# A change to a kernel

A Trainium2 kernel in raw Bass. Each change is traced through the code before it is run; then its result is given, and at the end why.

## The inputs

From the reference program:

~~~python
kernel_name = 'mk_decoder_postln_d2_seqx_r8_7c4b15'
~~~

The reference program's inputs, by name, type and shape:

~~~text
x: float32 [4, 256, 128]
ctx_1024: float32 [4, 256, 128]
L0_attn_W: float32 [128, 128]
L0_attn_ln_gamma: float32 [128]
L0_attn_ln_beta: float32 [128]
L0_attn_eta: float32 []
L0_attn_lam_logit: float32 []
L0_xattn_igate_kernel: float32 [384, 4]
L0_xattn_igate_bias: float32 [4]
L0_xattn_fgate_kernel: float32 [384, 4]
L0_xattn_fgate_bias: float32 [4]
L0_xattn_outnorm_scale: float32 [128]
L0_ffn_router_w: float32 [128, 14]
L0_ffn_w1: float32 [14, 128, 256]
L0_ffn_b1: float32 [14, 256]
L0_ffn_w2: float32 [14, 256, 128]
L0_ffn_b2: float32 [14, 128]
L1_attn_Wq: float32 [128, 128]
L1_attn_Wk: float32 [128, 128]
L1_attn_Wv: float32 [128, 128]
L1_attn_Wo: float32 [128, 128]
L1_attn_norm_w: float32 [16]
L1_xattn_Wq: float32 [128, 128]
L1_xattn_bq: float32 [128]
L1_xattn_Wk: float32 [128, 128]
L1_xattn_bk: float32 [128]
L1_xattn_Wv: float32 [128, 128]
L1_xattn_bv: float32 [128]
L1_xattn_Wo: float32 [128, 128]
L1_xattn_bo: float32 [128]
L1_ffn_w1_w: float32 [512, 128]
L1_ffn_w1_s: float32 [512]
L1_ffn_w2_w: float32 [512, 128]
L1_ffn_w2_s: float32 [512]
L1_ffn_h1_w: float32 [512, 512]
L1_ffn_h1_s: float32 [512]
L1_ffn_h2_w: float32 [512, 512]
L1_ffn_h2_s: float32 [512]
L1_ffn_w3_w: float32 [128, 512]
L1_ffn_w3_s: float32 [128]
~~~

## The kernel

This version passes the check below. Parts that the changes do not touch are left out, as marked.

~~~python
from contextlib import ExitStack
import numpy as np
import concourse.bass as bass
import concourse.mybir as mybir
F32 = mybir.dt.float32
BF16 = mybir.dt.bfloat16
I32 = mybir.dt.int32
U32 = mybir.dt.uint32
ALU = mybir.AluOpType
ACT = mybir.ActivationFunctionType
AX = mybir.AxisListType
P = 128
D = 128
NB = 4
S = 256
T = NB * S
NT = T // P
HALVES = S // P
DH = 8
# ... lines 20 to 24 left out
LH, LD = 8, 16
# ... lines 26 to 30 left out
def const_table():
# ... lines 32 to 34 left out
    parts = {
        "ident": (p == q),
        "bones": (p // DH == q // DH),
        "causal": np.concatenate([p <= q, np.ones((P, P)), p <= q], 1),
        "hm32": (p % 32 // DH == np.arange(32)[None, :] // DH),
        "pw": np.broadcast_to(t[None, :] + 1, (P, C)),
        "lag": np.broadcast_to(t[None, 1:], (P, C - 1)),
        "age": np.where(p % 32 < C, C - 1 - p % 32, 0),
        "hm4": (p // XD == np.arange(XH)[None, :]),
        "hm8": (p // LD == np.arange(LH)[None, :]),
        "first": np.broadcast_to(np.arange(E * NT)[None, :] % NT > 0, (P, E * NT)),
        "full": np.broadcast_to(P * np.arange(NT)[None, :], (P, NT)),
        "seg": np.broadcast_to(np.arange(NSEG)[None, :], (P, NSEG)),
        "rank": np.broadcast_to(E - np.arange(E)[None, :], (P, E)),
# ... lines 49 to 58 left out
def decoder(nc, x, ctx, xT_d, ctxT_d, consts, cbf, w, out, upto=99):
    es = ExitStack()
    with es:
        def sb(name, shape, dt=F32):
            return es.enter_context(nc.sbuf_tensor(name, shape, dt))
        def sem(name):
            return es.enter_context(nc.semaphore(name))
        cst = sb("cst", [P, NCONST])
        def K(name):
            a, b = CONST[name]
            return cst[:, a:b]
# ... lines 70 to 73 left out
        xT = sb("xT", [P, T])
        xN = sb("xN", [P, NT, D])
        zN = sb("zN", [P, NT, D])
        aN = sb("aN", [P, NT, D])
        bN = sb("bN", [P, NT, D])
# ... lines 79 to 81 left out
        ps = es.enter_context(nc.psum_tensor("ps", [P, 8, 512], F32))
# ... lines 83 to 92 left out
        ld_g0 = sem("ld_gamma_beta")
# ... lines 94 to 101 left out
        xt_ps = sem("xt_ps")
        xt_sb = sem("xt_sb")
# ... lines 104 to 108 left out
        g0 = sb("g0", [P, 2, D])
# ... lines 110 to 115 left out
        l1w = sb("l1w", [P, 4, D])
# ... lines 117 to 129 left out
        ys_scr = nc.dram_tensor("ys_scr", [NSEG * P, D], F32, kind="Internal").ap()
        u_scr = nc.dram_tensor("u_scr", [NB, S, D], F32, kind="Internal").ap()
        q_scr = nc.dram_tensor("q_scr", [2, NB, 3, AD, AH * S], BF16, kind="Internal").ap()
        block = es.enter_context(nc.Block())
        NPR = NB * NJ * (C - 1)
        work = sb("work", [P, 8 * T + 4 * NPR])
        kT = work[:, 0:T]
        kN = work[:, T:2 * T].rearrange("p (n d) -> p n d", d=D)
        kd = work[:, 2 * T:4 * T].rearrange("p (j d) -> p j d", d=D)
        X = work[:, 4 * T:6 * T].rearrange("p (v t) -> p v t", v=2)
        Uall = work[:, 6 * T:8 * T].rearrange("p (j d) -> p j d", d=D)
        prod = work[:, 8 * T:8 * T + 2 * NPR].rearrange("p (s c) -> p s c", s=2)
        tmp = work[:, 8 * T + 2 * NPR:]
        S4 = sb("S4", [P, NB, 32])
        pwt = sb("pwt", [P, 2 * C])
        sc = sb("sc", [P, 12])
        nbl = sb("nbl", [P, C - 1])
        npw = sb("npw", [P, C])
        kap = sb("kap", [P, NT * 16])
        Nn = arena[:, :].rearrange("p (l t) -> p l t", t=T)
        lam_e = sem("lam_e")
        lam_ln = sem("lam_ln")
        lam_dve = sem("lam_dve")
        lam_pw = sem("lam_pw")
# ... lines 154 to 159 stand in the diff
        pr_ok = sem("pair_products")
        n_ps = sem("n_ps")
        n_sb = sem("n_sb")
        x_ok = sem("x_ok")
        fs_ok = sem("early_substituted")
        fs_sb = sem("early_in_sbuf")
        fs_late = sem("late_substituted")
        pool_step = sem("pool_step")
        J_DVE = 7
        ch_u = sem("chain_u_ps")
        ch_us = sem("chain_u_sb")
        ch_s = sem("chain_s_ps")
        ch_ss = sem("chain_s_sb")
        u_out = sem("u_out")
        u_in = sem("u_in")
        vn_ps = sem("vn_ps")
        y_done = sem("y_done")
        N_LAGS = C - 1
        n_of = [NJ * NB // 2 * (C - d) for d in range(1, C)]
        def sync_program(e):
            e.dma_start(kT[:, :], xT_d).then_inc(ld_k, 16)
            e.dma_start(lamb[:, 0:1], w["lam_logit"].partition_broadcast(P)).then_inc(ld_lam, 16)
            e.dma_start(lamb[:, 1:2], w["eta"].partition_broadcast(P)).then_inc(ld_lam, 16)
            e.dma_start(cst[:, :], consts).then_inc(ld_c, 16)
# ... lines 184 to 187 left out
            e.dma_start(xN[:, :, :], x.rearrange("(n p) d -> p n d", p=P)).then_inc(ld_x, 16)
            e.dma_start(g0[:, 0, :], w["ln_gamma"].partition_broadcast(P)).then_inc(ld_g0, 16)
            e.dma_start(g0[:, 1, :], w["ln_beta"].partition_broadcast(P)).then_inc(ld_g0, 16)
# ... lines 191 to 200 left out
            e.dma_start(xs_scr.rearrange("(s p) d -> p s d", p=P),
                        zero[:, :].unsqueeze(1).broadcast_to([P, NSEG, D])).then_inc(ld_moe, 16)
# ... lines 203 to 207 left out
            for i, n in enumerate(("lqT", "lkT", "lvT", "loT")):
                e.dma_start(l1w[:, i, :], w[n]).then_inc(ld_l1, 16)
            e.dma_start(nrm[:, :], w["norm_w"].partition_broadcast(P)).then_inc(ld_l1, 16)
            for i, n in enumerate(("aWq", "aWk", "aWv", "aWo")):
                e.dma_start(axw[:, i, :], w[n]).then_inc(ld_l1, 16)
            e.dma_start(abq[:, :], w["abqk"]).then_inc(ld_l1, 16)
            for i, n in enumerate(("abv", "abo")):
# ... lines 215 to 229 left out
            e.dma_start(aN[:, :, :], u_scr.rearrange("b (n p) d -> p (b n) d", p=P)).then_inc(u_in, 16)
# ... lines 231 to 233 left out
        def done(ins, wait=True):
            steps["n"] += 1
            ins.then_inc(v, 1)
            if wait:
                nc.vector.wait_ge(v, steps["n"])
        def rsqrt(src, n):
            e = nc.vector
            done(e.tensor_scalar(rs_t[:, 0:n].bitcast(I32), src.bitcast(I32), 1, None, ALU.logical_shift_right))
            done(e.tensor_scalar(rs_y[:, 0:n].bitcast(I32), rs_t[:, 0:n].bitcast(I32), -1.0, 1597463007.0,
                                 ALU.mult, ALU.add))
            for _ in range(3):
                done(e.tensor_tensor(rs_t[:, 0:n], rs_y[:, 0:n], rs_y[:, 0:n], ALU.mult))
                done(e.scalar_tensor_tensor(rs_t[:, 0:n], rs_t[:, 0:n], -0.5, src, ALU.mult, ALU.mult))
                done(e.scalar_tensor_tensor(rs_y[:, 0:n], rs_t[:, 0:n], 1.5, rs_y[:, 0:n], ALU.add, ALU.mult))
        def norm_stats(src):
            e = nc.vector
            for n in range(NT):
                done(e.bn_stats(stats[:, n, :], src[:, n, :]), wait=(n == NT - 1))
            for n in range(NT):
                done(e.bn_aggr(mv[:, n, :], stats[:, n, :]), wait=(n == NT - 1))
            done(e.tensor_scalar(rs_v[:, 0:NT], mv[:, :, 1], LN_EPS, None, ALU.add))
            rsqrt(rs_v[:, 0:NT], NT)
        def layer_norm(src, dst, last_sem=None):
            norm_stats(src)
            for n in range(NT):
                i = nc.vector.tensor_scalar(dst[:, n, :], src[:, n, :], mv[:, n, 0:1], rs_y[:, n:n + 1],
                                            ALU.subtract, ALU.mult)
                if last_sem is None:
                    done(i, wait=(n == NT - 1))
# ... lines 263 to 265 left out
        def pe_turn(src, ready, base):
            k = turns["pe"]
            turns["pe"] += 1
            for n in range(NT):
                nc.tensor.wait_ge(ready, base + n + 1)
                if k and n == 0:
                    nc.tensor.wait_ge(xt_sb, 2 * k)
                nc.tensor.transpose(ps[:, 6 + n // 4, (n % 4) * P:(n % 4 + 1) * P], src[:, n, :],
                                    K("ident")).then_inc(xt_ps, 1)
        def act_turn(dst):
            k = turns["act"]
            turns["act"] += 1
            for h in range(2):
                nc.scalar.wait_ge(xt_ps, NT * k + 4 * (h + 1))
                nc.scalar.copy(dst[:, h * 512:(h + 1) * 512], ps[:, 6 + h, :]).then_inc(xt_sb, 1)
# ... lines 281 to 283 left out
        def substitute(e, count, base, rhs, scratch, j0, j1):
# ... lines 285 to 287 left out
            for s in range(C - 1):
                n = C - 1 - s
                pairs = bass.AP(arena, j0 * C + s + 1, [[(C - 1) * T, P], [S, NB], [C, nj], [T + 1, n]])
                for a in range(2):
                    t4 = scratch[:, a * NB * nj * n:(a + 1) * NB * nj * n].rearrange("p (b j t) -> p b j t", b=NB, j=nj)
                    if s:
                        e.wait_ge(count, n_done - 1)
                    e.tensor_tensor(t4, pairs, Xc[a][:, :, j0:j1, s:s + 1].broadcast_to([P, NB, nj, n]),
                                    ALU.mult).then_inc(count, 1)
                    n_done += 1
                for a in range(2):
                    t4 = scratch[:, a * NB * nj * n:(a + 1) * NB * nj * n].rearrange("p (b j t) -> p b j t", b=NB, j=nj)
                    e.wait_ge(count, n_done - 1)
                    row = Xc[a][:, :, j0:j1, s + 1:]
                    i = e.tensor_tensor(row, row, t4, ALU.add)
                    if s == C - 2 and a:
                        e_last = i
                    else:
                        i.then_inc(count, 1)
                        n_done += 1
            return e_last
        def pool_delta(e):
            e.memset(zero[:, :], 0.0).then_inc(zero_ok, 1)
            e.memset(S4[:, :, :], 0.0).then_inc(pool_init, 1)
            e.wait_ge(v_sb, 1)
# ... lines 313 to 318 stand in the diff
            e.wait_ge(lam_dve, 1)
            e.activation(sc[:, 3:4], sc[:, 0:1], ACT.Exp, scale=-1.0).then_inc(lam_e, 1)
            e.activation(sc[:, 4:5], lamb[:, 0:1], ACT.Exp, scale=-1.0).then_inc(lam_e, 1)
            e.wait_ge(lam_e, 1)
            e.activation(sc[:, 5:6], sc[:, 3:4], ACT.Ln, bias=1.0).then_inc(lam_ln, 1)
            e.wait_ge(lam_dve, 2)
            e.wait_ge(ld_c, 16)
            e.activation(pwt[:, :], cst[:, CONST["pw"][0]:CONST["age"][1]], ACT.Exp,
                         scale=sc[:, 6:7]).then_inc(lam_pw, 1)
            e.wait_ge(v_ps, 2)
            e.copy(chunks(X[:, 0, :], J_DVE, NJ), chunks(X_ps[0], J_DVE, NJ)).then_inc(v_sb, 1)
            e.wait_ge(scal_ok, 1)
            i = 0
            for lag in range(1, C):
                for h in range(2):
                    e.wait_ge(n_ps, i + 1)
                    dst = Nn[:, lag - 1, :].rearrange("p (c t) -> p c t", t=C)[:, 32 * h:32 * h + 32, lag:]
                    e.activation(dst, ps[:, 2 + i % 4, 0:n_of[lag - 1]].rearrange("p (c t) -> p c t", c=32),
                                 ACT.Copy, scale=nbl[:, lag - 1:lag]).then_inc(n_sb, 1)
                    i += 1
            e.wait_ge(ld_x, 16 * 5)
            for b in range(NB):
                q = slice(32 * b, 32 * b + C)
                e.activation(kd[q, :, :], kd[q, :, :], ACT.Tanh).then_inc(kd_tanh, 1)
            e.activation(kN[:, :, :], xN[:, :, :], ACT.Tanh).then_inc(tanh_k, 1)
            for b in range(NB):
                q = slice(32 * b, 32 * b + C)
                e.wait_ge(kd_tanh, b + 1)
                e.activation(kd[q, :, :], kd[q, :, :], ACT.Copy, scale=sc[q, 11:12]).then_inc(kd_ok, 1)
            e.wait_ge(fs_ok, 1)
            for a in range(2):
                e.copy(chunks(X[:, a, :], 0, J_DVE), chunks(X_ps[a], 0, J_DVE)).then_inc(fs_sb, 1)
        def dve_delta(e):
            e.wait_ge(ld_lam, 32)
            done(e.scalar_tensor_tensor(sc[:, 0:1], lamb[:, 0:1], -1.0, lamb[:, 0:1], ALU.mult, ALU.max), wait=False)
            done(e.tensor_scalar(sc[:, 1:2], lamb[:, 0:1], 0.0, None, ALU.min))
            e.nop().then_inc(lam_dve, 1)
            e.wait_ge(tanh_k, 1)
# ... lines 357 to 365 left out
            done(e.tensor_scalar(sc[:, 7:8], sc[:, 4:5], 1.0, None, ALU.add))
            done(e.reciprocal(sc[:, 8:9], sc[:, 7:8]))
            done(e.tensor_scalar(sc[:, 9:10], sc[:, 8:9], -1.0, 1.0, ALU.mult, ALU.add))
            done(e.tensor_scalar(sc[:, 9:10], sc[:, 9:10], lamb[:, 1:2], 1.0 / DH, ALU.mult, ALU.mult))
            done(e.tensor_scalar(sc[:, 10:11], sc[:, 9:10], -1.0, None, ALU.mult))
            e.wait_ge(lam_ln, 1)
            e.tensor_tensor(sc[:, 6:7], sc[:, 1:2], sc[:, 5:6], ALU.subtract).then_inc(lam_dve, 1)
            products(2)
            e.wait_ge(lam_pw, 1)
            done(e.tensor_scalar(nbl[:, :], pwt[:, C:2 * C - 1], sc[:, 10:11], None, ALU.mult))
            done(e.tensor_scalar(npw[:, :], pwt[:, 0:C], -1.0, None, ALU.mult))
            done(e.tensor_scalar(sc[:, 11:12], pwt[:, 2 * C - 1:2 * C], sc[:, 9:10], None, ALU.mult))
# ... lines 378 to 380 left out
            for dst, j0, j1 in ((X[:, 1, :], J_DVE, NJ), (X_ps[1], 0, J_DVE)):
                done(e.tensor_tensor(chunks(dst, j0, j1), chunks(kT, j0, j1),
                                     npw[:, :].unsqueeze(1).unsqueeze(1).broadcast_to([P, NB, j1 - j0, C]), ALU.mult))
# ... lines 384 to 388 left out
            for j in range(NJ):
# ... lines 390 to 395 left out
                done(e.tensor_tensor(t3, ps[:, 4:8, 0:32], K("hm32").unsqueeze(1).broadcast_to([P, NB, 32]), ALU.mult))
                e.scalar_tensor_tensor(S4[:, :, :], S4[:, :, :], pwt[:, C - 1:C], t3, ALU.mult, ALU.add).then_inc(ch_ss, 1)
        def pe_delta(e):
            e.wait_ge(tanh_k, 1)
# ... lines 400 to 405 left out
            for lag in range(1, C):
                e.wait_ge(pr_ok, lag)
                for h in range(2):
# ... lines 409 to 411 left out
                    e.matmul(ps[:, 2 + i % 4, 0:n], K("bones"), prod[:, lag % 2, h * n:(h + 1) * n],
# ... lines 413 to 415 left out
            for j in range(NJ):
# ... lines 417 to 420 left out
                for b in range(NB):
                    for g in range(4):
                        q = slice(32 * g, 32 * g + 32)
                        c0 = b * S + j * C
                        m = e.matmul(ps[32 * b:32 * b + C, g, 0:32], X[q, 0, c0:c0 + C], cst[q, CONST["ident"][0] + 32 * g:CONST["ident"][0] + 32 * g + 32],
                                     start=True, stop=(j == 0))
                if j:
                    e.wait_ge(ch_ss, j)
                    for g in range(4):
                        for b in range(NB):
                            q = slice(32 * g, 32 * g + 32)
                            c0 = b * S + j * C
                            m = e.matmul(ps[32 * b:32 * b + C, g, 0:32], X[q, 1, c0:c0 + C], S4[q, b, :],
                                         start=False, stop=True)
                m.then_inc(ch_u, 1)
                if j == NJ - 1:
                    break
                e.wait_ge(ch_us, j + 1)
                if j == 0:
                    e.wait_ge(kd_ok, NB)
                for b in range(NB):
                    q = slice(32 * b, 32 * b + C)
                    for g in range(4):
                        m = e.matmul(ps[32 * g:32 * g + 32, 4 + b, 0:32], kd[q, j, 32 * g:32 * g + 32],
                                     Uall[q, j, 32 * g:32 * g + 32], start=True, stop=True)
                m.then_inc(ch_s, 1)
            e.wait_ge(ch_us, NJ)
            for n in range(NT):
                m = e.matmul(ps[:, n // 4, (n % 4) * P:(n % 4 + 1) * P], kT[:, n * P:(n + 1) * P], W0[:, :],
# ... lines 450 to 460 stand in the diff
            e.wait_ge(vn_ps, 1)
            done(e.scalar_tensor_tensor(zN[:, :, :].rearrange("p n d -> p (n d)"),
                                        ps[:, 0:2, :].rearrange("p b c -> p (b c)"), 2.0,
# ... lines 464 to 471 stand in the diff
        LATE = {}
        def turn(n_before):
            def pe(e):
                pe_turn(xN, ln_out, NT * n_before)
            def act(e):
                act_turn(xT)
            phases["pe"].append(pe)
            phases["act"].append(act)
        turn(0)
        wgc = sb("wgc", [P, 2 * XH])
        gc = sb("gc", [P, NT, 2 * XH])
        gt = sb("gt", [P, NT, 2 * XH])
        nf = sb("nf", [P, NT, XH])
        af = sb("af", [P, NT, XH])
        lf = sb("lf", [P, HALVES, 16])
        gg = sb("gg", [P, HALVES, 16])
        cs = sb("cs", [P, HALVES, 16])
        enm = sb("enm", [P, HALVES, 16])
        gT = sb("gT", [16, S])
        mT = sb("mT", [16, 2, S])
        m3 = sb("m3", [96, S], BF16)
        mp = sb("mp", [16, 2, S], BF16)
        Qz = arena[:, 0:8 * T].rearrange("p (h t) -> p h t", t=T)
# ... lines 495 to 533 left out
        def dve_mlstm_gates(e):
            e.wait_ge(ld_w1, 80)
            e.tensor_tensor(wgc[:, :], wg[:, 1, :], wg[:, 2, :], ALU.add).then_inc(gate_w, 1)
            e.wait_ge(gate_c, 1)
            done(e.tensor_tensor(gc[:, :, :], ps[:, 5, 0:64].rearrange("p (n g) -> p n g", n=NT),
                                 wgb[:, :].unsqueeze(1).broadcast_to([P, NT, 2 * XH]), ALU.add))
        def dve_mlstm(e):
            e.wait_ge(xt_sb, 2)
            for h in range(XH):
                e.tensor_scalar(Qz[:, h, :], xT[:, :], K("hm4")[:, h:h + 1], None, ALU.mult).then_inc(qz_ok, 1)
            e.wait_ge(gate_x, 1)
            done(e.tensor_tensor(gt[:, :, :], ps[:, 4, 0:64].rearrange("p (n g) -> p n g", n=NT), gc[:, :, :], ALU.add))
            f = gt[:, :, XH:]
            done(e.tensor_scalar(nf[:, :, :], f, 0.0, None, ALU.min), wait=False)
# ... lines 548 to 567 left out
            done(e.tensor_tensor(mT[:, 1, :], mT[:, 1, :], mp[:, 0, :], ALU.subtract), wait=False)
# ... lines 569 to 571 left out
            e.tensor_tensor(enm[:, :, :], ps[:, 5, 256:288].rearrange("p (f k) -> p f k", f=HALVES), cs[:, :, :],
                            ALU.add).then_inc(em_in, 1)
# ... lines 574 to 580 left out
            def normalise(b):
# ... lines 582 to 586 left out
                done(e.tensor_scalar(nrm_a[:, :, 0:XH], nrm_a[:, :, 0:XH], 1e-6, None, ALU.add))
                done(e.reciprocal(nrm_s[:, :, 0:XH], nrm_a[:, :, 0:XH]))
                e.tensor_tensor(aN[:, 2 * b:2 * b + 2, :].rearrange("p f (h k) -> p f h k", k=XD), tt[:, :, :, 0:XD],
                                nrm_s[:, :, 0:XH].unsqueeze(3).broadcast_to([P, HALVES, XH, XD]), ALU.mult).then_inc(h_sb, 1)
# ... lines 591 to 597 left out
            g32 = aN[:, :, :].rearrange("p n (h k) -> p (n h) k", k=XD)
            b32 = bN[:, :, :].rearrange("p n (h k) -> p (n h) k", k=XD)
            G = NT * XH
            done(e.tensor_reduce(hs1[:, 0:G], g32, AX.X, ALU.add))
            done(e.tensor_scalar(hs1[:, 0:G], hs1[:, 0:G], 1.0 / XD, None, ALU.mult))
            done(e.tensor_tensor(g32, g32, hs1[:, 0:G].unsqueeze(2).broadcast_to([P, G, XD]), ALU.subtract))
            done(e.tensor_tensor(b32, g32, g32, ALU.mult))
            done(e.tensor_reduce(hs1[:, 0:G], b32, AX.X, ALU.add))
            done(e.tensor_scalar(rs_v[:, 0:G], hs1[:, 0:G], 1.0 / XD, LN_EPS, ALU.mult, ALU.add))
            rsqrt(rs_v[:, 0:G], G)
            done(e.tensor_tensor(g32, g32, rs_y[:, 0:G].unsqueeze(2).broadcast_to([P, G, XD]), ALU.mult))
            done(e.tensor_tensor(aN[:, :, :], aN[:, :, :], ons[:, :].unsqueeze(1).broadcast_to([P, NT, D]), ALU.mult))
            done(e.tensor_tensor(zN[:, :, :], aN[:, :, :], xN[:, :, :], ALU.add))
            layer_norm(zN, xN, ln_out)
        def act_mlstm(e):
# ... lines 613 to 618 left out
            def decays(k):
                b, h = divmod(k, XH)
# ... lines 621 to 625 left out
            def take_out(b):
# ... lines 627 to 629 left out
                e.copy(Oxs[:, :], ps[:, 4, :]).then_inc(o_sb, 1)
# ... lines 631 to 641 left out
        def pe_mlstm(e):
            e.wait_ge(xt_sb, 2)
            for n in range(NT):
                m = e.matmul(ps[:, 4, 8 * n:8 * n + 8], xT[:, n * P:(n + 1) * P], wg[:, 0, :], start=True, stop=True)
            m.then_inc(gate_x, 1)
            e.wait_ge(lf_ok, 1)
            e.matmul(ps[:, 4, 64:80], K("causal")[:, 0:P], lf[:, 0, :], start=True, stop=True)
            e.matmul(ps[:, 4, 80:96], K("causal")[:, P:2 * P], lf[:, 0, :], start=True, stop=False)
            e.matmul(ps[:, 4, 80:96], K("causal")[:, 0:P], lf[:, 1, :], start=False, stop=True).then_inc(cs_ps, 1)
            e.wait_ge(gg_ok, 1)
            e.transpose(ps[0:16, 5, 0:P], gg[:, 0, :], K("ident"))
            e.transpose(ps[0:16, 5, P:S], gg[:, 1, :], K("ident")).then_inc(gT_ps, 1)
            e.wait_ge(m_ok, 1)
            e.transpose(ps[:, 5, 256:272], mT[:, 0, 0:P], K("ident")[0:16, 0:16])
            e.transpose(ps[:, 5, 272:288], mT[:, 0, P:S], K("ident")[0:16, 0:16]).then_inc(mN_ps, 1)
            e.wait_ge(m3_ok, 1)
            e.wait_ge(qz_ok, XH)
            def logits(k):
                b, h = divmod(k, XH)
# ... lines 661 to 670 left out
                e.matmul(ps[:, 2 + k % 2, 0:S], ctxT[:, c0:c0 + P], Qz[:, h, c0:c0 + S], start=True, stop=True)
                e.matmul(ps[:, 2 + k % 2, S:384], ctxT[:, c0 + P:c0 + S], Qz[:, h, c0 + P:c0 + S],
                         start=True, stop=True).then_inc(s_ps, 1)
            def mix(u):
                b, g = divmod(u, XH // 2)
# ... lines 676 to 685 left out
            def to_tokens(b):
# ... lines 687 to 691 left out
                for f in range(HALVES):
                    for g in range(2):
                        i = 2 * f + g
                        m = e.transpose(ps[:, 5, i * P:(i + 1) * P], Oxs[:, g * S + f * P:g * S + (f + 1) * P], K("ident"))
# ... lines 696 to 761 left out
        def pool_moe(e):
            e.wait_ge(pos_ok, 1)
            e.wait_ge(ld_moe, 16 * 6)
            for n in range(NT):
                e.indirect_dma_start(xs_scr, bass.IndirectOffsetOnAxis(ap=pos[:, n:n + 1].bitcast(U32), axis=0),
                                     xN[:, n, :], None).then_inc(sorted_out, 16)
            LATE["pool_keys"](e)
            e.wait_ge(ys_out, 48)
            for n in range(NT):
                e.indirect_dma_start(aN[:, n, :], None, ys_scr,
                                     bass.IndirectOffsetOnAxis(ap=pos[:, n:n + 1].bitcast(U32), axis=0)).then_inc(y_in[n // 4], 16)
        def pe_moe(e):
            e.wait_ge(xt_sb, 4)
            e.wait_ge(ld_moe, 16 * 6)
            for n in range(NT):
                m = e.matmul(ps[:, 4, E * n:E * (n + 1)], xT[:, n * P:(n + 1) * P], wr[:, :], start=True, stop=True)
# ... lines 778 to 780 left out
            for c in range(2):
                m = e.matmul(ps[:, 5, c * NT * E:(c + 1) * NT * E], K("causal")[:, c * P:(c + 1) * P],
# ... lines 783 to 786 left out
            def turn_in(s):
# ... lines 788 to 791 left out
                e.transpose(ps[:, s % 2, 0:P], xs[:, s, :], K("ident")).then_inc(xt2_ps, 1)
# ... lines 793 to 817 left out
        def act_moe(e):
            e.wait_ge(dl_ok, 1)
            e.activation(bN[:, 0, 0:NT * E].rearrange("p (n e) -> p n e", e=E), dl[:, :, :], ACT.Exp).then_inc(ex_ok, 1)
# ... lines 821 to 829 left out
        def dve_moe(e):
            e.wait_ge(lg_ps, 1)
            lg = ps[:, 4, 0:NT * E].rearrange("p (n e) -> p n e", e=E)
            done(e.tensor_reduce(mx8[:, 0, :], lg, AX.X, ALU.max))
            e.tensor_tensor(dl[:, :, :], lg, mx8[:, 0, :].unsqueeze(2).broadcast_to([P, NT, E]), ALU.subtract).then_inc(dl_ok, 1)
            e.wait_ge(dl_ok, 1)
            done(e.tensor_scalar(oh[:, :, :], dl[:, :, :], 0.0, None, ALU.is_equal))
            done(e.tensor_tensor(oh[:, :, :], oh[:, :, :], K("rank").unsqueeze(1).broadcast_to([P, NT, E]), ALU.mult))
            done(e.tensor_reduce(mx8[:, 1, :], oh[:, :, :], AX.X, ALU.max))
            e.tensor_tensor(oh[:, :, :], oh[:, :, :], mx8[:, 1, :].unsqueeze(2).broadcast_to([P, NT, E]), ALU.is_equal).then_inc(oh_ok, 1)
            e.wait_ge(ex_ok, 1)
            done(e.tensor_reduce(mx8[:, 0, :], bN[:, 0, 0:NT * E].rearrange("p (n e) -> p n e", e=E), AX.X, ALU.add))
# ... lines 842 to 845 left out
            done(e.tensor_tensor_scan(cnt[:, 1].rearrange("p e n -> p (e n)"), K("first"), cnt[:, 0].rearrange("p e n -> p (e n)"),
                                      0.0, ALU.mult, ALU.add))
            g8 = big[:, 0:NT, :].rearrange("p n e -> p e n")
            done(e.tensor_tensor(g8, cnt[:, 1, :, NT - 1:NT].broadcast_to([P, E, NT]),
                                 K("full").unsqueeze(1).broadcast_to([P, E, NT]), ALU.is_gt))
            done(e.tensor_reduce(ne[:, 0, :], g8, AX.X, ALU.add))
            done(e.tensor_tensor_scan(ne[:, 1, :], K("causal")[:, P:P + E], ne[:, 0, :], 0.0, ALU.mult, ALU.add))
            done(e.tensor_tensor(ne[:, 2, :], ne[:, 1, :], ne[:, 0, :], ALU.subtract), wait=False)
            done(e.tensor_tensor(cnt[:, 2], cnt[:, 1], cnt[:, 0], ALU.subtract))
            done(e.scalar_tensor_tensor(cnt[:, 2], ne[:, 2, :].unsqueeze(2).broadcast_to([P, E, NT]), float(P), cnt[:, 2],
                                        ALU.mult, ALU.add))
            done(e.tensor_tensor(cnt[:, 3], rank, cnt[:, 2], ALU.add))
            done(e.tensor_tensor(cnt[:, 3], cnt[:, 3], oh[:, :, :].rearrange("p n e -> p e n"), ALU.mult))
            done(e.tensor_reduce(posf[:, :], cnt[:, 3].rearrange("p e n -> p n e"), AX.X, ALU.add))
            e.tensor_scalar(pos[:, :], posf[:, :], -1.0, None, ALU.add).then_inc(pos_ok, 1)
            done(e.tensor_tensor(big, ne[:, 1:2, :].broadcast_to([P, NSEG, E]), K("seg").unsqueeze(2).broadcast_to([P, NSEG, E]),
                                 ALU.is_le))
            done(e.tensor_reduce(eidf[:, :], big, AX.X, ALU.add))
# ... lines 864 to 874 left out
            for i in range(-1, NSEG + 2):
# ... lines 876 to 880 left out
                if 0 <= i - 2 < NSEG:
                    s = i - 2
                    e.wait_ge(y_ps, s + 1)
                    e.tensor_tensor(ys[:, s, :], ps[:, 6 + s % 2, 0:D],
                                    b2r[:, bass.ds(experts.pop(s), 1), :].rearrange("p o d -> p (o d)"), ALU.add).then_inc(ys_ok, 1)
            for n in range(NT):
                if n % 4 == 0:
                    e.wait_ge(y_in[n // 4], 64)
                done(e.scalar_tensor_tensor(zN[:, n, :], aN[:, n, :], mx8[:, 2, n:n + 1], xN[:, n, :], ALU.mult, ALU.add),
                     wait=(n == NT - 1))
            layer_norm(zN, xN, ln_out)
# ... lines 892 to 898 left out
        KTs = work[:, 0:T]
        Qs = work[:, T:2 * T]
        oT = work[:, 2 * T:3 * T]
        Vl = arena[:, 8 * T:10 * T].rearrange("p (n h k) -> p n h k", n=NT, h=LH)
        Osb = work[:, 8 * T:9 * T]
        CL = work[:, 3 * T:6 * T].rearrange("p (s c) -> p s c", s=8)
        lq_ps = sem("lq_ps")
        lv_ps = sem("lv_ps")
        lq_sb = sem("lq_sb")
        lk_sb = sem("lk_sb")
        lv_sb = sem("lv_sb")
        vl_one = sem("vl_one")
        lz_ok = sem("lz_ok")
        ls_ps = sem("ls_ps")
        lc_sb = sem("lc_sb")
        lo_ps = sem("lo_ps")
        lo_sb = sem("lo_sb")
        lt_ps = sem("lt_ps")
        lh_sb = sem("lh_sb")
        lm_ok = sem("linear_heads_mixed")
        ly_ps = sem("ly_ps")
        NLH = NB * LH
        def pool_linear(e):
# ... lines 922 to 944 stand in the diff
                         start=True, stop=True).then_inc(ls_ps, 1)
            def mix(u):
                b, g = divmod(u, LH // 4)
# ... lines 948 to 953 stand in the diff
                for i in range(4):
                    m = e.matmul(ps[32 * i:32 * i + 32, 4 + b % 2, g * S + P:(g + 1) * S], Vl[:, 2 * b + 1, 4 * g + i, :],
                                 CL[:, (4 * u + i) % 8, S:384], start=False, stop=True, skip_group_check=True)
# ... lines 957 to 962 stand in the diff
                    f, g = divmod(i, 2)
                    m = e.transpose(ps[:, 6 + b % 2, i * P:(i + 1) * P], Osb[:, (b % 2) * 512 + g * S + f * P:(b % 2) * 512 + g * S + (f + 1) * P],
                                    K("ident"))
# ... lines 966 to 971 stand in the diff
                    to_tokens(k // LH - 1)
            mix(NLH // 4 - 1)
            to_tokens(NB - 1)
        def pe_linear_out(e):
            e.wait_ge(xt_sb, 8)
            for n in range(NT):
                m = e.matmul(ps[:, 4 + n // 4, (n % 4) * P:(n % 4 + 1) * P], oT[:, n * P:(n + 1) * P], l1w[:, 3, :],
# ... lines 979 to 991 stand in the diff
                if b >= 2:
# ... lines 993 to 1001 stand in the diff
                su, ab = nrm_s[:, :, 0:LH], nrm_a[:, :, 0:LH]
                done(e.tensor_copy(su, tt[:, :, :, LD]))
                done(e.scalar_tensor_tensor(ab, su, -1.0, su, ALU.mult, ALU.max))
                done(e.tensor_scalar(ab, ab, 1.0, None, ALU.max))
                done(e.reciprocal(su, ab))
                e.tensor_tensor(aN[:, 2 * b:2 * b + 2, :].rearrange("p f (h k) -> p f h k", k=LD), tt[:, :, :, 0:LD],
                                su.unsqueeze(3).broadcast_to([P, HALVES, LH, LD]), ALU.mult).then_inc(lh_sb, 1)
            for k in range(NLH):
                e.wait_ge(ls_ps, k + 1)
# ... lines 1011 to 1016 stand in the diff
            e.wait_ge(lh_sb, NB)
            g16 = aN[:, :, :].rearrange("p n (h k) -> p (n h) k", k=LD)
            b16 = bN[:, :, :].rearrange("p n (h k) -> p (n h) k", k=LD)
            G = NT * LH
            done(e.tensor_tensor(b16, g16, g16, ALU.mult))
            done(e.tensor_reduce(hs1[:, 0:G], b16, AX.X, ALU.add))
            done(e.tensor_scalar(rs_v[:, 0:G], hs1[:, 0:G], 1.0 / LD, LN_EPS, ALU.mult, ALU.add))
            rsqrt(rs_v[:, 0:G], G)
            done(e.tensor_tensor(g16, g16, rs_y[:, 0:G].unsqueeze(2).broadcast_to([P, G, LD]), ALU.mult))
            done(e.tensor_tensor(g16, g16, nrm[:, :].unsqueeze(1).broadcast_to([P, G, LD]), ALU.mult))
            e.nop().then_inc(lm_ok, NT)
            e.wait_ge(ly_ps, 1)
            done(e.tensor_tensor(zN[:, :, :], ps[:, 4:6, :].rearrange("p b (n d) -> p (b n) d", d=D), xN[:, :, :], ALU.add))
            layer_norm(zN, xN, ln_out)
        def turn_heads(ready):
            phases["pe"].append(lambda e: pe_turn(aN, ready, 0))
            phases["act"].append(lambda e: act_turn(oT))
        if upto >= 3:
            phases["pool"].append(pool_linear)
            phases["act"].append(act_linear)
            phases["dve"].append(dve_linear)
            phases["pe"].append(pe_linear)
            turn_heads(lm_ok)
# ... lines 1040 to 1103 left out
                    break
                j.then_inc(kstep, 1)
                e.wait_ge(kstep, n + 1)
                e.tensor_tensor(kr, kf if i == 0 else kr, kp[:, i, :], ALU.subtract).then_inc(kstep, 1)
                e.wait_ge(kstep, n + 2)
                n += 2
            e.wait_ge(kp_out, 16 * NB)
            e.memset(Qs_raw[2], 0.0).then_inc(slot_clear, 1)
            e.memset(Ks_raw[1], ONES).then_inc(slot_clear, 1)
        def sync_keys(e):
            e.wait_ge(kp_ok, 1)
            for b in range(NB):
                e.dma_start(q_scr[1, b].rearrange("c d (h t) -> (d h) c t", t=S),
                            kp[:, :, b * S:(b + 1) * S]).then_inc(kp_out, 16)
        def pool_softmax(e):
            e.wait_ge(lo_ps, NLH // 4)
            e.memset(Ks_raw[0], ONES).then_inc(slot_clear, 1)
            e.memset(Qs_raw[0], 0.0).then_inc(slot_clear, 1)
            e.memset(Vx[:, :, :, AD:], 1.0).then_inc(vx_one, 1)
            e.memset(Qs_raw[1], 0.0).then_inc(slot_clear, 1)
            e.memset(Ks_raw[2], ONES).then_inc(slot_clear, 1)
        def pe_values(e):
            for n in range(NT):
                m = e.matmul(ps[:, 2 + n // 4, (n % 4) * P:(n % 4 + 1) * P], ctxT[:, n * P:(n + 1) * P], axw[:, 2, :],
# ... lines 1128 to 1135 stand in the diff
            def score(s):
                b, r = divmod(s, NSJ)
                f, hp = divmod(r, AH // 2)
                if s >= 2:
                    e.wait_ge(as_used, s - 1)
                for h in range(2):
                    m = e.matmul(ps[:, s % 2, h * S:(h + 1) * S], Qt[b % NSLOT][0:NR, 2 * hp + h, f * P:(f + 1) * P],
                                 Kt[b % NSLOT][0:NR, 2 * hp + h, :], start=True, stop=True)
                m.then_inc(as_ps, 1)
            def turn_max(b):
                e.wait_ge(as_used, NSJ * (b + 1))
                if b >= 2:
                    e.wait_ge(ah_sb, b - 1)
                e.transpose(ps[0:32, 6, 0:P], mS[:, b % 2, :], K("ident")).then_inc(am_ps, 1)
            def logits(t):
                b, h = divmod(t, AH)
                if t >= 2:
                    e.wait_ge(ap_sb, t - 1)
                if h == 0:
                    e.wait_ge(am_row[b % 2], 48 * (b // 2 + 1))
                for f in range(HALVES):
                    m = e.matmul(ps[:, 2 + t % 2, f * S:(f + 1) * S], Kt[b % NSLOT][:, h, f * P:(f + 1) * P], Qt[b % NSLOT][:, h, :],
                                 start=True, stop=True)
                m.then_inc(at_ps, 1)
            def mix(u):
                b, g = divmod(u, AH // 4)
# ... lines 1162 to 1169 left out
            def to_tokens(b):
# ... lines 1171 to 1174 left out
                for i in range(8):
                    f, g = divmod(i, 4)
                    m = e.transpose(ps[:, 6 + f, g * P:(g + 1) * P], Ox[:, g * S + f * P:g * S + (f + 1) * P], K("ident"))
# ... lines 1178 to 1195 left out
        def pe_softmax_out(e):
            e.wait_ge(xt_sb, 12)
# ... lines 1198 to 1215 left out
        def take(e, b):
# ... lines 1217 to 1219 left out
            e.copy(Ox[:, :], ps[:, 4:6, :].rearrange("p b c -> p (b c)")).then_inc(ao_sb, 1)
        def dve_softmax(e):
            e.wait_ge(ld_l1, 16 * 12)
            e.tensor_scalar(bq8[:, :], abq[:, 0:1], float(AD) ** -0.5, None, ALU.mult).then_inc(bq_ok, 1)
            for b in range(NB):
# ... lines 1225 to 1231 left out
                if b == 0:
                    e.wait_ge(vx_one, 1)
                    e.wait_ge(av_ps, 1)
                    for f in range(2):
                        i = e.tensor_tensor(Vx[:, 4 * f:4 * f + 4, :, 0:AD],
                                            ps[:, 2 + f, :].rearrange("p (n h k) -> p n h k", h=AH, k=AD),
                                            abr[:, 0, :].rearrange("p (h k) -> p h k", k=AD).unsqueeze(1).broadcast_to([P, 4, AH, AD]),
                                            ALU.add)
                    i.then_inc(av_sb, 1)
            done(e.tensor_tensor(xb[:, :, :], xN[:, :, :], abr[:, 1:2, :].broadcast_to([P, NT, D]), ALU.add))
            def maxima(s):
                b, r = divmod(s, NSJ)
                f, hp = divmod(r, AH // 2)
# ... lines 1245 to 1247 left out
                e.tensor_reduce(mS[:, b % 2, 4 * hp + f:4 * hp + f + 3:2], ps[:, s % 2, :].rearrange("p (h k) -> p h k", h=2),
                                AX.X, ALU.max, negate=True).then_inc(as_used, 1)
# ... lines 1250 to 1260 left out
            def normalise(b):
# ... lines 1262 to 1264 left out
                e.tensor_tensor(aN[:, 2 * b:2 * b + 2, :].rearrange("p f (h k) -> p f h k", k=AD), tt[:, :, :, 0:AD],
                                nrm_s[:, :, :].unsqueeze(3).broadcast_to([P, HALVES, AH, AD]), ALU.mult).then_inc(ah_sb, 1)
# ... lines 1267 to 1278 left out
            done(e.tensor_tensor(zN[:, :, :], ps[:, 4:6, :].rearrange("p b (n d) -> p (b n) d", d=D), xb[:, :, :], ALU.add))
            layer_norm(zN, xN, ln_out)
        PAIRS_Q = ((0, 3), (1, 2), (2, 1))
        PAIRS_K = ((0, 3), (0, 2), (0, 1))
        def sync_softmax(e):
# ... lines 1284 to 1289 left out
            def load_queries(b):
                row = 0
                for c, n in PAIRS_Q:
                    e.dma_start(Qt[b % NSLOT][row:row + n * AD, :, :].rearrange("p h t -> p (h t)"),
                                q_scr[0, b, c].unsqueeze(0).broadcast_to([n, AD, AH * S])).then_inc(slot_ld[b % NSLOT], 16)
# ... lines 1295 to 1314 left out
            for b in range(NSLOT, NB):
                e.wait_ge(at_ps, AH * (b - NSLOT + 1))
                load_keys(b)
                load_queries(b)
            for b in range(2, NB):
                load_max(b)
        LATE.update(values=pe_values, pe_keys=pe_keys, act_keys=act_keys, pool_keys=pool_keys, sync_keys=sync_keys)
        if upto >= 4:
            phases["sync"].append(sync_softmax)
            phases["pool"].append(pool_softmax)
            phases["act"].append(act_softmax)
            phases["dve"].append(dve_softmax)
            phases["pe"].append(pe_softmax)
            turn_heads(ax_ok)
            phases["pe"].append(pe_softmax_out)
            turn(4)
        fa = work[:, 0:4 * T].rearrange("p (b k t) -> p b k t", b=2, k=4)
        fb = work[:, 4 * T:8 * T].rearrange("p (b k t) -> p b k t", b=2, k=4)
        sg = work[:, 8 * T:10 * T].rearrange("p (s t) -> p s t", s=4)
        g_ps = sem("g_ps")
        u_ps = sem("u_ps")
        sg_ok = sem("sg_ok")
        h1_ok = sem("h1_ok")
        gel_ps = sem("gel_ps")
# ... lines 1339 to 1348 stand in the diff
                e.matmul(ps[:, 2 * (j % 4), :], fw1[:, m * P:(m + 1) * P], xT[:, t], start=True, stop=True).then_inc(g_ps, 1)
                e.matmul(ps[:, 2 * (j % 4) + 1, :], fw2[:, m * P:(m + 1) * P], xT[:, t], start=True, stop=True).then_inc(u_ps, 1)
            for j in range(16):
                layer, blk, m = j // 8, (j // 4) % 2, j % 4
                if j < 8:
                    e.wait_ge(h1_ok, max(4 * (blk + 1), j // 2 + 5))
                else:
                    e.wait_ge(gel_ok, max(4 * (blk + 1), j - 7))
                wt, src = ((fh1, fa), (fh2, fb))[layer]
                for k in range(4):
                    i = e.matmul(ps[:, j % 8, :], wt[:, k, m * P:(m + 1) * P], src[:, blk, k, :], start=(k == 0), stop=(k == 3))
                i.then_inc(gel_ps, 1)
            for n in range(NT):
                blk = n // 4
                if n % 4 == 0:
                    e.wait_ge(gel_ok, 12 + 4 * blk)
                for k in range(4):
                    i = e.matmul(ps[:, blk, (n % 4) * P:(n % 4 + 1) * P], fa[:, blk, k, (n % 4) * P:(n % 4 + 1) * P], fw3[:, k, :],
                                 start=(k == 0), stop=(k == 3))
                if n % 4 == 3:
                    i.then_inc(fy_ps, 1)
        def act_ffn(e):
            for j in range(8):
                e.wait_ge(g_ps, j + 1)
# ... lines 1373 to 1375 left out
            for j in range(16):
                layer, blk, m = j // 8, (j // 4) % 2, j % 4
                e.wait_ge(gel_ps, j + 1)
                if j >= 8:
                    e.wait_ge(gel_ps, 12 if blk == 0 else 16)
                dst = (fb, fa)[layer]
                e.activation(dst[:, blk, m, :], ps[:, j % 8, :], ACT.Gelu, scale=fsc[:, 2 + layer, m:m + 1]).then_inc(gel_ok, 1)
        def dve_ffn(e):
# ... lines 1384 to 1388 left out
            for b in range(2):
                e.wait_ge(fy_ps, b + 1)
                q = slice(4 * b, 4 * b + 4)
                done(e.tensor_tensor(aN[:, q, :], ps[:, b, :].rearrange("p (n d) -> p n d", d=D),
                                     fs3[:, :].unsqueeze(1).broadcast_to([P, 4, D]), ALU.mult))
                done(e.tensor_tensor(zN[:, q, :], aN[:, q, :], xN[:, q, :], ALU.add))
            layer_norm(zN, xN, ln_out)
# ... lines 1396 to 1399 left out
        def sync_tail(e):
            e.wait_ge(ln_out, NT * N_NORMS[0])
            e.dma_start(out.rearrange("(n p) d -> p n d", p=P), xN[:, :, :]).then_inc(fin, 16)
# ... lines 1403 to 1427 left out
def _arrays(inputs):
# ... lines 1429 to 1440 left out
    return {
        "x": c(g["x"].reshape(T, D)), "ctx": c(g["ctx_1024"].reshape(T, D)),
        "xT": c(g["x"].reshape(T, D).T), "ctxT": c(g["ctx_1024"].reshape(T, D).T),
# ... lines 1444 to 1460 left out
def _program(nc, arrays, mybir_, upto=99):
# ... lines 1462 to 1464 left out
    fixed = ("x", "ctx", "xT", "ctxT", "consts", "cbf")
    decoder(nc, a["x"], a["ctx"], a["xT"], a["ctxT"], a["consts"], a["cbf"],
# ... lines 1467 to 1476 left out
~~~

## The check

Each version is built for the chip and then run in the instruction-level simulator with its race detector on. The run must end, and the outputs must be finite and agree with the reference within bounds. A version can fail by a data race, a semaphore race, a deadlock, NaN or inf, wrong values, a read of memory that it has not written, or a refusal by the build. The simulator fills memory that was never written with NaN and refuses most reads of bytes that still belong to an earlier tile.

## Change 1, to the kernel above

~~~diff
--- before.py
+++ after.py
@@ -154,6 +154,7 @@
         tanh_k = sem("tanh_k")
         kd_tanh = sem("kd_tanh")
         kd_ok = sem("kd_ok")
+        kap_ok = sem("kap_ok")
         v_ps = sem("v_ps")
         v_sb = sem("v_sb")
         scal_ok = sem("scal_ok")
@@ -313,6 +314,18 @@
             e.wait_ge(x_ok, 1)
             e.wait_ge(n_sb, 2 * N_LAGS)
             substitute(e, pool_step, 0, (X[:, 0, :], X[:, 1, :]), prod.rearrange("p s c -> p (s c)"), J_DVE, NJ).then_inc(fs_late, 1)
+            e.wait_ge(tanh_k, 2)
+            e.tensor_tensor(bN[:, :, :], kN[:, :, :], kN[:, :, :], ALU.mult).then_inc(kap_ok, 1)
+            e.wait_ge(kap_ok, 1)
+            k8 = bN[:, :, :].rearrange("p n (h k) -> p (n h) k", k=DH)
+            for i, n in enumerate((4, 2)):
+                e.tensor_tensor(k8[:, :, 0:n], k8[:, :, 0:n], k8[:, :, n:2 * n], ALU.add).then_inc(kap_ok, 1)
+                e.wait_ge(kap_ok, 2 + i)
+            e.tensor_tensor(kap[:, :], k8[:, :, 0], k8[:, :, 1], ALU.add).then_inc(kap_ok, 1)
+            e.wait_ge(kap_ok, 4)
+            e.tensor_scalar(kap[:, :], kap[:, :], sc[:, 10:11], 1.0, ALU.mult, ALU.add).then_inc(kap_ok, 1)
+            e.wait_ge(ld_g0, 32)
+            e.tensor_tensor(bN[:, :, :], xN[:, :, :], g0[:, 1:2, :].broadcast_to([P, NT, D]), ALU.add).then_inc(kap_ok, 1)
         def act_delta(e):
             e.wait_ge(ld_k, 16)
             e.activation(kT[:, :], kT[:, :], ACT.Tanh).then_inc(tanh_k, 1)
@@ -450,11 +463,8 @@
                              start=True, stop=True)
             m.then_inc(vn_ps, 1)
         def dve_delta_out(e):
-            e.wait_ge(tanh_k, 2)
-            done(e.tensor_tensor(bN[:, :, :], kN[:, :, :], kN[:, :, :], ALU.mult))
-            done(e.tensor_reduce(kap[:, :], bN[:, :, :].rearrange("p n (h k) -> p (n h) k", k=DH), AX.X, ALU.add))
-            done(e.tensor_scalar(kap[:, :], kap[:, :], sc[:, 10:11], 1.0, ALU.mult, ALU.add))
             e.wait_ge(u_in, 16)
+            e.wait_ge(kap_ok, 6)
             done(e.tensor_tensor(aN[:, :, :].rearrange("p n (h k) -> p (n h) k", k=DH),
                                  aN[:, :, :].rearrange("p n (h k) -> p (n h) k", k=DH),
                                  kap[:, :].unsqueeze(2).broadcast_to([P, NT * 16, DH]), ALU.mult))
@@ -464,8 +474,7 @@
                                         aN[:, :, :].rearrange("p n d -> p (n d)"), ALU.mult, ALU.subtract))
             layer_norm(zN, aN)
             e.wait_ge(ld_g0, 32)
-            done(e.tensor_tensor(aN[:, :, :], aN[:, :, :], g0[:, 0:1, :].broadcast_to([P, NT, D]), ALU.mult), wait=False)
-            done(e.tensor_tensor(bN[:, :, :], xN[:, :, :], g0[:, 1:2, :].broadcast_to([P, NT, D]), ALU.add))
+            done(e.tensor_tensor(aN[:, :, :], aN[:, :, :], g0[:, 0:1, :].broadcast_to([P, NT, D]), ALU.mult))
             done(e.tensor_tensor(zN[:, :, :], aN[:, :, :], bN[:, :, :], ALU.add))
             layer_norm(zN, xN, ln_out)
         phases = {"sync": [], "pool": [pool_delta], "act": [act_delta], "dve": [dve_delta, dve_delta_out], "pe": [pe_delta]}
@@ -922,23 +931,25 @@
             e.wait_ge(pv_ps, NXH // 2)
             e.memset(Vl[:, :, :, LD:], 1.0).then_inc(vl_one, 1)
         def pe_linear(e):
-            e.wait_ge(xt_sb, 6)
+            e.wait_ge(xt_sb, 5)
             e.wait_ge(ld_l1, 16 * 12)
             e.wait_ge(ys_ok, NSEG)
-            for i in range(2):
-                for b in range(2):
-                    e.matmul(ps[:, 2 * i + b, :], l1w[:, i, :], xT[:, b * 512:(b + 1) * 512], start=True, stop=True).then_inc(lq_ps, 1)
+            def project(b, bank):
+                for i in range(2):
+                    e.matmul(ps[:, bank + i, :], l1w[:, i, :], xT[:, b * 512:(b + 1) * 512], start=True, stop=True).then_inc(lq_ps, 1)
+            project(0, 0)
+            e.wait_ge(xt_sb, 6)
             for n in range(NT):
                 m = e.matmul(ps[:, 4 + n // 4, (n % 4) * P:(n % 4 + 1) * P], xT[:, n * P:(n + 1) * P], l1w[:, 2, :],
                              start=True, stop=True)
             m.then_inc(lv_ps, 1)
-            e.wait_ge(lz_ok, LH)
-            e.wait_ge(lk_sb, 1)
-            e.wait_ge(lv_sb, 1)
             def scores(k):
                 b, h = divmod(k, LH)
                 if k >= 4:
                     e.wait_ge(lc_sb, k - 3)
+                if k % (2 * LH) == 0:
+                    e.wait_ge(lk_sb, k // (2 * LH) + 1)
+                e.wait_ge(lz_ok, k + 1)
                 c0 = b * S
                 e.matmul(ps[:, k % 4, 0:S], KTs[:, c0:c0 + P], Qz[:, h, c0:c0 + S], start=True, stop=True)
                 e.matmul(ps[:, k % 4, S:384], KTs[:, c0 + P:c0 + S], Qz[:, h, c0 + P:c0 + S],
@@ -948,6 +959,8 @@
                 if g == 0 and b >= 2:
                     e.wait_ge(lo_sb, b - 1)
                 e.wait_ge(lc_sb, 4 * (u + 1))
+                if u == 0:
+                    e.wait_ge(lv_sb, 1)
                 for i in range(4):
                     e.matmul(ps[32 * i:32 * i + 32, 4 + b % 2, g * S:(g + 1) * S], Vl[:, 2 * b, 4 * g + i, :],
                              CL[:, (4 * u + i) % 8, 0:S], start=True, stop=True)
@@ -957,6 +970,7 @@
                 m.then_inc(lo_ps, 1)
             def to_tokens(b):
                 e.wait_ge(lo_sb, b + 1)
+                e.wait_ge(lk_sb, 2)
                 if b >= 2:
                     e.wait_ge(lh_sb, b - 1)
                 for i in range(4):
@@ -966,6 +980,8 @@
                 m.then_inc(lt_ps, 1)
             for k in range(NLH):
                 scores(k)
+                if k == 3:
+                    project(1, 6)
                 if k % 4 == 1 and k > 4:
                     mix((k - 5) // 4)
                 if k % LH == 4 and k > LH:
@@ -979,13 +995,17 @@
                              start=True, stop=True)
             m.then_inc(ly_ps, 1)
         def act_linear(e):
+            e.wait_ge(lq_ps, 1)
+            e.copy(Qs[:, 0:512], ps[:, 0, :]).then_inc(lq_sb, 1)
             e.wait_ge(lq_ps, 2)
-            e.copy(Qs[:, :], ps[:, 0:2, :].rearrange("p b c -> p (b c)")).then_inc(lq_sb, 1)
-            e.wait_ge(lq_ps, 4)
-            e.copy(KTs[:, :], ps[:, 2:4, :].rearrange("p b c -> p (b c)")).then_inc(lk_sb, 1)
+            e.copy(KTs[:, 0:512], ps[:, 1, :]).then_inc(lk_sb, 1)
             e.wait_ge(lv_ps, 1)
             e.wait_ge(vl_one, 1)
             e.copy(Vl[:, :, :, 0:LD], ps[:, 4:6, :].rearrange("p b (n h k) -> p (b n) h k", h=LH, k=LD)).then_inc(lv_sb, 1)
+            e.wait_ge(lq_ps, 3)
+            e.copy(Qs[:, 512:], ps[:, 6, :]).then_inc(lq_sb, 1)
+            e.wait_ge(lq_ps, 4)
+            e.copy(KTs[:, 512:], ps[:, 7, :]).then_inc(lk_sb, 1)
             e.wait_ge(kp_out, 16 * NB)
             for b in range(NB):
                 e.wait_ge(lo_ps, LH // 4 * (b + 1))
@@ -993,9 +1013,14 @@
                     e.wait_ge(lt_ps, b - 1)
                 e.copy(Osb[:, (b % 2) * 512:(b % 2) * 512 + 512], ps[:, 4 + b % 2, :]).then_inc(lo_sb, 1)
         def dve_linear(e):
-            e.wait_ge(lq_sb, 1)
-            for h in range(LH):
-                e.tensor_scalar(Qz[:, h, :], Qs[:, :], K("hm8")[:, h:h + 1], None, ALU.mult).then_inc(lz_ok, 1)
+            def one_head(k):
+                b, h = divmod(k, LH)
+                if h == 0:
+                    e.wait_ge(lq_sb, b // 2 + 1)
+                e.tensor_scalar(Qz[:, h, b * S:(b + 1) * S], Qs[:, b * S:(b + 1) * S], K("hm8")[:, h:h + 1], None,
+                                ALU.mult).then_inc(lz_ok, 1)
+            for k in range(LH):
+                one_head(k)
             def normalise(b):
                 e.wait_ge(lt_ps, b + 1)
                 tt = ps[:, 6 + b % 2, :].rearrange("p (f h k) -> p f h k", f=HALVES, h=LH)
@@ -1011,6 +1036,8 @@
                 if k >= 8 and k % 4 == 0:
                     e.wait_ge(lo_ps, k // 4 - 1)
                 e.tensor_tensor(CL[:, k % 8, :], ps[:, k % 4, 0:384], K("causal"), ALU.mult).then_inc(lc_sb, 1)
+                if k + LH < NLH:
+                    one_head(k + LH)
                 if k % LH == 6 and k > LH:
                     normalise(k // LH - 1)
             normalise(NB - 1)
@@ -1128,8 +1155,8 @@
                              start=True, stop=True)
             m.then_inc(av_ps, 1)
         def pe_softmax(e):
-            e.wait_ge(xt_sb, 10)
             for b in range(2):
+                e.wait_ge(xt_sb, 9 + b)
                 e.matmul(ps[:, b, :], axw[:, 0, :], xT[:, b * 512:(b + 1) * 512], start=True, stop=True).then_inc(aq_ps, 1)
             e.wait_ge(av_sb, 1)
             e.wait_ge(aq_sb, 2)
@@ -1339,10 +1366,13 @@
         gel_ok = sem("gel_ok")
         fy_ps = sem("fy_ps")
         def pe_ffn(e):
-            e.wait_ge(xt_sb, 14)
             e.wait_ge(ld_ffn, 16 * 7)
             for j in range(8):
                 blk, m = divmod(j, 4)
+                if j == 0:
+                    e.wait_ge(xt_sb, 13)
+                if j == 3:
+                    e.wait_ge(xt_sb, 14)
                 if j >= 4:
                     e.wait_ge(h1_ok, j - 3)
                 t = slice(blk * 512, (blk + 1) * 512)
~~~

### Trace

1. The diff, hunk by hunk.
 - Semaphore `kap_ok` is added.
 - `pool_delta` gains six GpSimd operations on `bN`, `kap`, `kN`, `sc`, `xN` and `g0`.
 - `dve_delta_out` loses the `kap` work and waits on `kap_ok` 6. The beta addition leaves its tail, and the gamma product now waits.
 - `pe_linear` projects half 0 into banks 0, 1 and half 1 into banks 6, 7. Its waits on `xt_sb`, `lk_sb`, `lz_ok` and `lv_sb` move.
 - `to_tokens` waits on `lk_sb` 2, and the loop calls `project(1, 6)` at k = 3.
 - `act_linear` copies by halves.
 - `dve_linear` masks one head of one batch at a time.
 - `pe_softmax` waits on `xt_sb` 9 and 10 in turn.
 - `pe_ffn` waits on 13 at j = 0 and 14 at j = 3.

2. Pool chain: do the counts match? The square raises `kap_ok` to 1 and is waited. The loop at i = 0 (n = 4) raises it to 2 and waits for 2. At i = 1 (n = 2) it reaches 3 and waits for 3. The addition into `kap` makes 4 and is waited, `tensor_scalar` makes 5, and the beta addition makes 6. The halvings read k8 columns 0:4 with 4:8, then 0:2 with 2:4, then 0 with 1, which is a full sum of DH = 8. Each output coincides exactly with its first input. The overwrite of `bN` by the beta addition follows `kap_ok` 4, so the last reader of `k8` has finished. The counts agree.

3. Pool inputs: who wrote them? `kN` is the second `tanh_k` increment, after `kT`; both are on ScalarE, so `wait_ge(tanh_k, 2)` covers it. That activation itself follows `wait_ge(ld_x, 16 * 5)`, so `xN` has landed. `g0` has `ld_g0` 32, two DMAs of 16. `sc[:, 10:11]` is written by a waited `done` before `lam_dve` reaches 2. ScalarE forms `pwt` and later `nbl`-scaled copies after that value, and the pool waits `n_sb` 2*N_LAGS before these lines. The scalar is ordered.

4. Engine legality and partitions: every new GpSimd operand is in SBUF; none is PSUM. The Trainium skill, "GPSIMD Engine Reference", warns that consecutive Pool instructions do not synchronise different cores. Here all data stay in their own partitions, and dependent steps carry waits as well. `kap` is [P, 128] and `k8[:, :, 0]` is [P, 8*16]. The shapes agree.

5. Can DVE read or overwrite too early? `dve_delta_out` waits `u_in` and `kap_ok` 6; the value 6 needs all six increments, `tensor_scalar` included. The first write to `xN` is the final `layer_norm`, after that wait. `zN = aN + bN` follows a waited gamma product. Could an earlier DVE line use `bN` as scratch, `t3` for instance? Its definition is left out. The printed lines show no such use.

6. Does the longer Pool stream create a cycle? `fs_late` is raised before the new waits. `tanh_k` 2 depends on ScalarE passing `n_sb` work and `ld_x`, neither of which needs the new lines. `g0` is queued by SP right after `xN`. No cycle appears.

7. Linear start: `xt_sb` 5 is the first half of the third turn, written by `act_turn` into `xT[:, 0:512]`. `project(0, 0)` reads only those columns and raises `lq_ps` to 1 and 2. The later `wait_ge(xt_sb, 6)` precedes the V matmuls, which read all of `xT`. Banks 0 and 1 were covered by the retained `ys_ok` wait. ScalarE copies bank 0 at `lq_ps` 1 and bank 1 at 2. `scores(0)` overwrites bank 0 after `lk_sb` 1 and `lz_ok` 1; the latter came from DVE after `lq_sb` 1. Both readers are closed.

8. Half 1: after `scores(3)`, `project(1, 6)` writes banks 6 and 7. Their last readers, the `act_turn` copies, ended at `xt_sb` 6. The MoE results in those banks were read before `ys_ok` NSEG. `lq_ps` becomes 3 and 4. ScalarE reaches those waits after the V copy, which needs only `lv_ps` and `vl_one`. `scores(0..3)` need `lz_ok` up to 4, and DVE issues eight heads before its loop. No cycle.

9. Do the transposes in banks 6 and 7 collide with these copies? `to_tokens(0)` is called at k = 12 and waits `lk_sb` 2. The `lq_sb` 2 copy precedes it on ScalarE, whose queue is strict FIFO in the Trainium skill's "PSUM" page. Besides, `lo_sb` 1 stands later still in that stream. Ordered.

10. Heads by hand: DVE at k = 0 masks head 8, b = 1, columns 256:512, under `lq_sb` 1. At k = 8 it masks head 16, b = 2, after `lq_sb` 2. At k = 23 it masks head 31, the last. PE's `scores(k)` needs `lz_ok` k+1: `scores(16)` needs 17, issued by DVE after the mask product of k = 8, which needs only `ls_ps` 9. `scores(31)` needs 32, issued at k = 23. `lk_sb` is checked at k = 0 and k = 16 for 1 and 2, matching halves of 512 columns. Each mask write touches columns of its own batch, so no reader of another batch overlaps.

11. `mix(0)` at k = 5 waits `lc_sb` 4 and `lv_sb` 1. That protects both `Vl` and banks 4, 5 against the V copy. DVE at k = 8 waits `lo_ps` 1, which `mix(0)` gives; at k = 12 it waits 2, from `mix(1)` at k = 9, needing `lc_sb` 8. DVE at k = 14 calls `normalise(0)`, needing `lt_ps` 1 from k = 12 on PE, which needs `lc_sb` 9. `lo_sb` 1 needs `kp_out`, whose producers precede this phase. The order progresses.

12. Softmax: b = 0 waits 9 and reads columns 0:512; b = 1 waits 10 and reads 512:1024. Banks 0 and 1 differ from banks 6 and 7, which ScalarE is still reading. Their previous DVE readers finished, since `mix(7)` waited `lc_sb` 32. Closed.

13. FFN: j = 0, 1, 2 use banks 0 to 5 and columns 0:512 under `xt_sb` 13. j = 3 uses banks 6, 7 and waits 14, so both turn copies are done. j = 4 is the first to read the second half and inherits 14. Closed.

14. Weighing: no fault follows from the printed lines. The riskiest new access is `project(1, 6)` into banks 6 and 7, closed by `e.wait_ge(xt_sb, 6)` before it and `e.wait_ge(lk_sb, 2)` in `to_tokens`. What remains is an unseen early use of `bN` in the delta phase. The forecast is a pass.

Verdict before the run: it passes the check (chance of passing: 86 in 100).

### Result

The version passed the check.

## Why change 1 passed

A near version failed with a data race:

~~~text
PsumBankConflict: PSUM bank conflict (core 0): Activation READ(ps) and the earlier PE WRITE(ps) both use PSUM bank 7, partitions 0-31, and nothing orders them: the earlier instruction is PE instruction #1726 and engine Activation is only synchronized with PE instructions through #1718.
Prior Instruction I-5616 :  PE Matmult out=[dt.float32@ps_set+3584:[[4096, 128], [1, 512]]] in=[dt.float32@xT_set:[[1024, 128], [1, 512]], dt.float32@fw2_set+384:[[512, 128], [1, 128]]] start_tensor_calc=True stop_tensor_calc=True tile_size=(128, 128) tile_position=(0, 0)  update:S[u_ps]++1
[cut]
~~~

From that version to this one:

~~~diff
--- before.py
+++ after.py
@@ -1370,6 +1370,8 @@
             for j in range(8):
                 blk, m = divmod(j, 4)
-                if m == 0:
-                    e.wait_ge(xt_sb, 13 + blk)
+                if j == 0:
+                    e.wait_ge(xt_sb, 13)
+                if j == 3:
+                    e.wait_ge(xt_sb, 14)
                 if j >= 4:
                     e.wait_ge(h1_ok, j - 3)
~~~

The FFN start is an easy place to break. The final turn still has ScalarE copying banks 6 and 7: `act_turn` copies `ps[:, 6 + h, :]` and raises `xt_sb` once per half, to 13 after bank 6 and to 14 after bank 7. The old kernel waited for 14 before any projection.

Now j = 0, 1, 2 write banks 0 to 5 from `xT` columns 0:512, so 13 is enough. At j = 3, `2 * (j % 4)` and its successor give banks 6 and 7, though `blk` is still 0. The line `if j == 3:` with `e.wait_ge(xt_sb, 14)` puts both copies before those writes. It also covers the second half of `xT`, first read at j = 4.

The near version waited for `13 + blk` only at m = 0, so 14 arrived at j = 4. Its message names the PE write at `ps_set+3584`, which is 7 × 512, bank 7, with `fw2_set+384` (m = 3) and `xT` offset 0. That is j = 3 against the Activation read in `act_turn`.

The message gives the broken rule: nothing orders two engines on one bank. The Trainium skill's PSUM page says such an overlap on a bank and quadrant raises an error on the chip. The chip outcome is not run for either version.

The trace in hindsight. The forecast was right. Step 13 decided it: banks 0 to 5 under 13, banks 6 and 7 only after 14.
Step 2, "Each output coincides exactly with its first input": true of the two halvings; the third addition writes `kap`, not `k8`.
Step 10, "which needs only `ls_ps` 9": DVE at k = 8 also waits `lo_ps` 1, since `k // 4 - 1` is 1; step 11 states it.
Step 14 ranks `project(1, 6)` as riskiest; the near run shows the FFN wait was at least as exposed.
Step 5 left the early use of `bN` open, and step 11's claim about `kp_out` rests on left-out lines: `sync_keys`, which raises it, is printed, but not where it is called or what raises `kp_ok`. The pass reports no fault from either in the simulator.

To carry over. When a full wait is split into half waits, check both the input columns each matmul reads and the PSUM banks it writes: a bank still being copied out may be reached before the second half of the input is.
